# A change to a kernel

A Trainium2 kernel in raw Bass. Each change is traced through the code before it is run; then its result is given, and at the end why.

## The inputs

From the reference program:

~~~python
kernel_name = 'mk_decoder_preln_d2_seqx_r8_81a32a'
~~~

The reference program's inputs, by name, type and shape:

~~~text
x: float32 [4, 512, 128]
ctx_1024: float32 [4, 77, 128]
L0_attn_wq: float32 [128, 1024]
L0_attn_wk: float32 [128, 1024]
L0_attn_wv: float32 [128, 1024]
L0_attn_wo: float32 [1024, 128]
L0_attn_proj: float32 [64, 64]
L0_attn_w1: float32 [128, 512]
L0_attn_b1: float32 [512]
L0_attn_w2: float32 [512, 128]
L0_attn_b2: float32 [128]
L0_attn_g1: float32 [128]
L0_attn_beta1: float32 [128]
L0_attn_g2: float32 [128]
L0_attn_beta2: float32 [128]
L0_xattn_Wq: float32 [128, 128]
L0_xattn_bq: float32 [128]
L0_xattn_Wk: float32 [128, 128]
L0_xattn_bk: float32 [128]
L0_xattn_Wv: float32 [128, 128]
L0_xattn_bv: float32 [128]
L0_ffn_W1: float32 [8, 128, 512]
L0_ffn_b1: float32 [8, 512]
L0_ffn_W2: float32 [8, 512, 128]
L0_ffn_b2: float32 [8, 128]
L0_ffn_Wg: float32 [128, 8]
L0_ffn_bg: float32 [8]
L1_attn_W_in: float32 [128, 512]
L1_attn_conv_w: float32 [256, 1, 4]
L1_attn_conv_b: float32 [256]
L1_attn_W_xproj: float32 [256, 33]
L1_attn_A_log: float32 [256, 16]
L1_attn_D: float32 [256]
L1_attn_W_out: float32 [256, 128]
L1_xattn_Wq: float32 [128, 128]
L1_xattn_Wk: float32 [128, 128]
L1_xattn_Wv: float32 [128, 128]
L1_ffn_Wg: float32 [128, 24]
L1_ffn_W1: float32 [24, 128, 512]
L1_ffn_b1: float32 [24, 512]
L1_ffn_W2: float32 [24, 512, 128]
L1_ffn_b2: float32 [24, 128]
L1_ffn_ln_hid_w: float32 [4, 512]
L1_ffn_ln_hid_b: float32 [4, 512]
L1_ffn_ln_out_w: float32 [128]
L1_ffn_ln_out_b: float32 [128]
~~~

## The kernel

This version passes the check below. Parts that the changes do not touch are left out, as marked.

~~~python
from contextlib import ExitStack
import concourse.bass as bass
from concourse import mybir
F32 = mybir.dt.float32
BF16 = mybir.dt.bfloat16
F32R = mybir.dt.float32r
I32 = mybir.dt.int32
ALU = mybir.AluOpType
ACT = mybir.ActivationFunctionType
AX = mybir.AxisListType
P = 128
def decoder(nc, a, out, stop=None):
    B, S, D = a["x"].shape
    T = S // P
    H, DH = 16, 64
    NPAIR = H * DH // P
    FF = a["L0_attn_w1"].shape[1]
    FC = FF // P
    SK = a["ctx_1024"].shape[1]
    E0 = a["L0_ffn_W1"].shape[0]
    DI = a["L1_attn_conv_w"].shape[0]
    IC = DI // P
    KC = a["L1_attn_conv_w"].shape[2]
    NS = a["L1_attn_A_log"].shape[1]
    NX = 2 * NS + 1
    E1 = a["L1_ffn_W1"].shape[0]
    V1 = DH + 1
    SCALE0 = float(D) ** -0.5
    BIG = 3.0e38
    assert D == P and T == 4 and FC == 4 and NPAIR == 8 and S == 512
    with ExitStack() as ctx:
        def sb(name, shape, dt=F32, at=ctx):
            return at.enter_context(nc.sbuf_tensor(name, shape, dt))
        def sem(name):
            return ctx.enter_context(nc.semaphore(name))
        bank = [ctx.enter_context(nc.psum_tensor(f"bank{i}", [P, 512], F32)) for i in range(8)]
        x_all = sb("x_all", [P, B * T, D])
        u_all = sb("u_all", [P, B * T, D])
# ... lines 39 to 48 left out
        slot_in = [sem(f"slot_in{k}") for k in range(NR)]
# ... lines 50 to 54 left out
        wqk = s1("wqk", [P, 2, H * DH])
        wv = s1("wv", [P, H * DH])
        wo = s1("wo", [P, NPAIR, D])
        w1 = s1("w1", [P, FF])
        w2 = s1("w2", [P, FC, D])
        projd = s1("projd", [P, P])
        b2bc = s1("b2bc", [P, D])
        e0w1 = s1("e0w1", [P, E0, FF])
        e0w2 = s1("e0w2", [P, E0, FC, D])
        e0b2 = s1("e0b2", [E0, D])
        e0wg = s1("e0wg", [P, E0])
        e0bg = s1("e0bg", [P, E0])
        win = s1("win", [P, 2 * DI])
        wxp = s1("wxp", [P, IC, NX])
        wout = s1("wout", [P, IC, D])
        convw = s1("convw", [P, IC, KC])
# ... lines 71 to 74 left out
        kxT = s1("kxT", [P, 2, B * SK])
        sxA = s1("sxA", [P, 2, B * SK])
        sx0 = s1("sx0", [1, B * SK])
        vx = s1("vx", [SK, 2, B, D])
        x_in = two("x_in", [P, T, D])
# ... lines 80 to 84 left out
        xn = two("xn", [P, T, D])
        xh = two("xh", [P, T, D])
        xs = two("xs", [P, T, D])
        xr = two("xr", [P, T, D])
# ... lines 89 to 101 left out
        pd = two("pd", [P, T, SK])
        pp = two("pp", [P, T, SK])
# ... lines 104 to 106 left out
        lg = s1("lg", [P, T, E0])
        oh1 = two("oh1", [P, T, E0])
        oh2 = two("oh2", [P, T, E0])
        key = s1("key", [P, T, E0])
        l2 = s1("l2", [P, T, E0])
        m1 = two("m1", [P, T])
        m2 = two("m2", [P, T])
        mn = two("mn", [P, T])
        g1 = s1("g1", [P, T])
        g2 = two("g2", [P, T])
        comb = two("comb", [P, T, E0])
        xpad = two("xpad", [P, IC, S + KC - 1])
        ssm = two("ssm", [P, T, NX])
        sp_x = two("sp_x", [P, 8, T])
        dB = two("dB", [P, T, NS])
        yT = [kT, big[:, 6:8]]
        stm_f = stm[:].rearrange("p a c k -> p (a c k)")
        atm_f = atm[:].rearrange("p a t d -> p (a t d)")
        def part(flat, n, at, rows=P):
            return flat[0:rows, at:at + n]
        wx = part(stm_f, 6 * D, 0).rearrange("p (a d) -> p a d", a=6)
        ctx_in = part(stm_f, B * D, 6 * D, SK).rearrange("p (b d) -> p b d", b=B)
        bvbc = part(stm_f, D, 6 * D + B * D, SK)
        ctxT = part(atm_f, B * SK, 0)
        wxT = part(atm_f, 3 * D, B * SK).rearrange("p (a d) -> p a d", a=3)
        pT = [part(stm_f, S, q * S, SK) for q in range(2)]
        hmT = [part(stm_f, DI, 2 * S + q * DI, NS) for q in range(2)]
        combT = [part(atm_f, S, q * S, E0) for q in range(2)]
        cT = [part(atm_f, S, q * S, NS) for q in range(2)]
        cv = [eb, big[:, 0:2]]
        xc = [rb, big[:, 2:4]]
# ... lines 138 to 144 stand in the diff
        pre_act = sem("pre_act")
        vec = sem("vec")
        out_done = sem("out_done")
        names = ("var_ready rstd_ready ln_ready lnT_done hT_ready v_done v_act v_dve qk_done phi_parts phi_ready "
                 "kt_done ktm_ready state_done state_ready scores_done st_ready apply_done attn_evac atT_done atT_evac "
                 "y_done ff_done ff_ready sc_done sd_ready p_ready pT_done pT_ready lg_done comb_ready combT_done "
                 "combT_ready up_done up_act up_dve acc_done xz_done xp_ready cv_ready xc_ready sz_ready ssm_done ct_done "
                 "xcT_done xcT_ready ct_ready ssm_ready abs_ready u_ready w_ready l_ready db_ready hm_done hm_ready yt_done "
                 "yt_ready xs_ready xa_ready x_free md_ready me_ready x_kept neg_ready").split()
        in_turn = ("v_done v_act v_dve qk_done phi_parts phi_ready neg_ready kt_done ktm_ready state_done "
                           "state_ready scores_done st_ready apply_done attn_evac atT_done atT_evac ff_done ff_ready up_done "
                           "up_act up_dve acc_done combT_done combT_ready xz_done xp_ready sz_ready cv_ready xc_ready").split()
        s = {n: sem(n) if n in in_turn else [sem(f"{n}_{q}") for q in range(2)] for n in names}
        (var_ready, rstd_ready, ln_ready, lnT_done, hT_ready, v_done, v_act, v_dve, qk_done, phi_parts, phi_ready,
         kt_done, ktm_ready, state_done, state_ready, scores_done, st_ready, apply_done, attn_evac, atT_done, atT_evac,
         y_done, ff_done, ff_ready, sc_done, sd_ready, p_ready, pT_done, pT_ready, lg_done, comb_ready, combT_done,
         combT_ready, up_done, up_act, up_dve, acc_done, xz_done, xp_ready, cv_ready, xc_ready, sz_ready, ssm_done,
         ct_done, xcT_done, xcT_ready, ct_ready, ssm_ready, abs_ready, u_ready, w_ready, l_ready, db_ready, hm_done,
         hm_ready, yt_done, yt_ready, xs_ready, xa_ready, x_free, md_ready, me_ready, x_kept, neg_ready) = [s[n] for n in names]
        VEC_PRE, VEC_STEPS = 2, 190
# ... lines 165 to 171 stand in the diff
        block = ph.enter_context(nc.Block())
# ... lines 173 to 189 stand in the diff
            vec_rows(R_AB1, a["L0_attn_b1"])
            load(rows[R_EB1:R_EB1 + E0 * FC, :], a["L0_ffn_b1"].rearrange("e (c p) -> (e c) p", p=P))
            vec_rows(R_G1, a["L0_attn_g1"])
            vec_rows(R_BE1, a["L0_attn_beta1"])
            vec_rows(R_G2, a["L0_attn_g2"])
            vec_rows(R_BE2, a["L0_attn_beta2"])
            vec_rows(R_BQ, a["L0_xattn_bq"])
            vec_rows(R_BK, a["L0_xattn_bk"])
            vec_rows(R_CB, a["L1_attn_conv_b"])
# ... lines 199 to 223 stand in the diff
                for q in range(2):
                    sp.wait_ge(x_free[q], pr)
                    src = a["x"].rearrange("b (t p) d -> p b t d", p=P)[:, bass.ds(pr * 2 + q, 1), :, :]
                    sp.dma_start(x_in[q][:], src.rearrange("p b t d -> p (b t) d")).then_inc(x_loaded[q], 16)
        @block.gpsimd
        def _(pool):
            nc.gpsimd.memset(ident[:], 0.0).then_inc(consts, 1)
            nc.gpsimd.memset(mask[:], 1.0).then_inc(consts, 1)
            nc.gpsimd.memset(projd[:], 0.0).then_inc(consts, 1)
            pool.wait_ge(consts, 3)
            nc.gpsimd.affine_select(out=ident[:], in_=ident[:], compare_op=ALU.not_equal, fill=1.0, base=0,
                                    pattern=[[-1, P]], channel_multiplier=1)
            for c in (0, 2):
                nc.gpsimd.affine_select(out=mask[:, c * P:(c + 1) * P], in_=mask[:, c * P:(c + 1) * P],
                                        compare_op=ALU.is_ge, fill=0.0, base=0, pattern=[[1, P]],
                                        channel_multiplier=-1)
            nc.gpsimd.iota(iota8i[:], pattern=[[0, T], [1, E0]], base=0, channel_multiplier=0)
            nc.gpsimd.memset(ones_row[:], 1.0)
            nc.gpsimd.memset(half[:], -0.5)
            nc.gpsimd.memset(v_tm[:, :, :, DH:V1], 1.0)
            for q in range(2):
# ... lines 245 to 251 stand in the diff
                    nc.gpsimd.tensor_tensor(dst[:], ve[q][:], half[:], ALU.pow).then_inc(rstd_ready[q], 1)
                for q in range(2):
                    pool.wait_ge(x_loaded[q], at(pr, q, 16, 16))
                    nc.gpsimd.tensor_tensor(xs[q][:], x_in[q][:], b2bc[:].unsqueeze(1).to_broadcast([P, T, D]),
                                            ALU.add).then_inc(xs_ready[q], 1)
                    inverse_root(q, 0, rs[q])
                    inverse_root(q, 1, r2[q])
                for q in range(2):
                    pool.wait_ge(xa_ready[q], pr + 1)
                    pool.wait_ge(xs_ready[q], at(pr, q, 2, 1))
                    nc.gpsimd.tensor_tensor(xs[q][:], xs[q][:], xn[q][:], ALU.add).then_inc(xs_ready[q], 1)
                    inverse_root(q, 2, rs[q])
                for k in range(3, N_POW):
                    for q in range(2):
                        inverse_root(q, k, rs[q])
# ... lines 267 to 273 stand in the diff
                w, j0 = g // 2, 4 * (g % 2)
                for j in range(4):
                    l = tr(bank[g][:, j * P:(j + 1) * P], wqk[:, w, (j0 + j) * P:(j0 + j + 1) * P], ident[:])
                l.then_inc(pre_pe, 1)
            for g in range(4):
                pe.wait_ge(pre_act, 2 + g if g < 2 else 4 + g)
                for j in range(4):
                    l = mm(bank[4 + g % 2][:, j * P:(j + 1) * P], big[:, g, j * P:(j + 1) * P], projd[:],
                           start=True, stop=True)
                l.then_inc(pre_pe, 1)
            for b in range(B):
                l = tr(bank[0][:, b * SK:(b + 1) * SK], ctx_in[:, b, :], ident[0:SK, 0:SK])
            l.then_inc(pre_pe, 1)
            for i, w in enumerate((0, 4, 5)):
                l = tr(bank[1][:, i * P:(i + 1) * P], wx[:, w, :], ident[:])
            l.then_inc(pre_pe, 1)
            pe.wait_ge(pre_act, 11)
            mm(bank[2][:, 0:B * SK], wx[:, 1, :], ctxT[:], start=True, stop=True)
            mm(bank[3][:, 0:B * SK], wxT[:, 1, :], ctxT[:], start=True, stop=True).then_inc(pre_pe, 1)
            for i, w in enumerate((wx[:, 2, :], wxT[:, 2, :])):
                for b in range(B):
                    l = mm(bank[6 + i][0:SK, b * P:(b + 1) * P], ctxT[:, b * SK:(b + 1) * SK], w,
                           start=True, stop=True)
            l.then_inc(pre_pe, 1)
            pe.wait_ge(pre_act, 13)
            mm(bank[0][:, 0:B * SK], wxT[:, 0, :], kxT[:, 0, :], start=True, stop=True)
            mm(bank[1][:, 0:B * SK], wx[:, 3, :], kxT[:, 1, :], start=True, stop=True)
# ... lines 301 to 306 stand in the diff
                def to_features(q, k):
                    pe.wait_ge(ln_ready[q], at(pr, q, N_LN_ALL, k + 1))
                    for t in range(T):
                        l = tr(ps_t[:, t * P:(t + 1) * P], xh[q][:, t, :], ident[:])
                    l.then_inc(lnT_done[q], 1)
                    pe.wait_ge(hT_ready[q], at(pr, q, N_LN, k + 1))
                def down(q, dst, hid, w, n):
                    for t in range(T):
                        for c in range(n):
                            l = mm(dst[:, t * P:(t + 1) * P], hid[:, c, t * P:(t + 1) * P], w[:, c, :],
                                   start=(c == 0), stop=(c == n - 1))
                    l.then_inc(y_done[q], 1)
                def attention(q):
                    to_features(q, LN_ATT)
                    for n in range(2 * T):
                        t, h = n // 2, n % 2
                        if n >= 4:
                            pe.wait_ge((v_act, v_dve)[n % 2], at(pr, ATTENTION + q, 2 * T, q * T + (n - 4) // 2 + 1))
                        mm(four[n % 4][:], hT[q][:, t * P:(t + 1) * P], wv[:, h * 512:(h + 1) * 512],
                           start=True, stop=True).then_inc(v_done, 1)
                    def project(w, j):
                        if j:
                            pe.wait_ge(phi_ready, at(pr, ATTENTION + q, 2 * 2 * NPAIR, q * 2 * NPAIR + (2 * j - 1 + w)))
                        mm((ps_q, ps_k)[w][:], wqk[:, w, j * P:(j + 1) * P], hT[q][:], start=True, stop=True)\
                            .then_inc(qk_done, 1)
                    def scores(j, hh):
                        i, h0 = 2 * j + hh, hh * DH
                        r = slice(h0, h0 + DH)
                        if i == 0:
                            pe.wait_ge(v_act, at(pr, ATTENTION + q, 2 * T, q * T + T))
                            pe.wait_ge(v_dve, at(pr, ATTENTION + q, 2 * T, q * T + T))
# ... lines 338 to 406 left out
                    attn_to_features(NPAIR - 1)
                    pe.wait_ge(atT_evac, at(pr, ATTENTION + q, 2 * NPAIR, q * NPAIR + NPAIR))
                    down(q, y_bank[q], big, wo, NPAIR)
                def ffn(q):
                    to_features(q, LN_FFN)
                    for c in range(FC):
                        mm(four[c][:], w1[:, c * P:(c + 1) * P], hT[q][:], start=True, stop=True).then_inc(ff_done, 1)
                    pe.wait_ge(ff_ready, at(pr, ATTENTION + q, 2 * FC, q * FC + FC))
                    down(q, y_bank[q], big, w2, FC)
                def cross_scores(q, i):
                    to_features(q, (LN_X0, LN_X1)[i])
                    keys = sxA[:, i, :].rearrange("p (b k) -> p b k", b=B)[:, bass.ds(pr * 2 + q, 1), :]\
                        .rearrange("p b k -> p (b k)")
                    for t in range(T):
                        o = ps_s[q][:, t * SK:(t + 1) * SK]
                        l = mm(o, hT[q][:, t * P:(t + 1) * P], keys, start=True, stop=(i == 1))
                        if i == 0:
                            l = mm(o, ones_row[:], sx0[:].rearrange("p (b k) -> p b k", b=B)[:, bass.ds(pr * 2 + q, 1), :]
                                   .rearrange("p b k -> p (b k)"), start=False, stop=True)
                    l.then_inc(sc_done[q], 1)
                def cross_probs(q, i):
                    pe.wait_ge(p_ready[q], at(pr, q, 2, i + 1))
                    if q:
                        pe.wait_ge(pT_ready[0], pr * 2 + (i + 1))
                    for t in range(T):
                        l = tr(ps_t[0:SK, t * P:(t + 1) * P], pp[q][:, t, :], ident[:])
                    l.then_inc(pT_done[q], 1)
                def cross_values(q, i):
                    pe.wait_ge(pT_ready[q], at(pr, q, 2, i + 1))
                    vals = vx[:, i, bass.ds(pr * 2 + q, 1), :].rearrange("p b k -> p (b k)")
                    for t in range(T):
# ... lines 438 to 443 stand in the diff
                    l.then_inc(lg_done[q], 1)
                def experts(q):
                    def up(e):
                        for c in range(FC):
                            if e:
                                pe.wait_ge((up_act, up_dve)[c % 2], at(pr, EXPERTS + q, 2 * 2 * E0, q * 2 * E0 + 2 * (e - 1) + c // 2 + 1))
                            mm(four[(c + 2) % 4][:], e0w1[:, e, c * P:(c + 1) * P], hT[q][:], start=True, stop=True)\
                                .then_inc(up_done, 1)
                    pe.wait_ge(comb_ready[q], pr + 1)
                    for t in range(T):
                        l = tr(ps_t[0:E0, t * P:(t + 1) * P], comb[q][:, t, :], ident[:])
                    l.then_inc(combT_done, 1)
                    up(0)
                    pe.wait_ge(combT_ready, pr * 2 + q + 1)
                    if q:
                        pe.wait_ge(acc_done, pr * (2 * E0) + E0)
                    for t in range(T):
                        l = mm(ps_q[:, t * P:(t + 1) * P], combT[q][:, t * P:(t + 1) * P], e0b2[:], start=True, stop=True)
                    l.then_inc(y_done[q], 1)
                    for e in range(E0):
                        if e + 1 < E0:
                            up(e + 1)
                        pe.wait_ge(up_act, at(pr, EXPERTS + q, 2 * 2 * E0, q * 2 * E0 + 2 * e + 2))
                        pe.wait_ge(up_dve, at(pr, EXPERTS + q, 2 * 2 * E0, q * 2 * E0 + 2 * e + 2))
                        if e:
                            pe.wait_ge(acc_done, at(pr, EXPERTS + q, 2 * E0, q * E0 + e))
                        down(q, (ps_k, ps_q)[e % 2], big[:, 4 * (e % 2):4 * (e % 2) + 4, :], e0w2[:, e], FC)
                def ssm_in(q):
                    to_features(q, LN_SSM)
                    if q:
                        pe.wait_ge(xp_ready, at(pr, STATE_SPACE, 2 * IC, IC))
                        pe.wait_ge(sz_ready, at(pr, STATE_SPACE, 2 * IC, IC))
                    for c in range(4):
                        mm(four[c][:], win[:, c * P:(c + 1) * P], hT[q][:], start=True, stop=True).then_inc(xz_done, 1)
                def ssm_proj(q):
                    pe.wait_ge(xc_ready, at(pr, STATE_SPACE + q, 2 * IC, q * IC + IC))
                    for t in range(T):
                        for c in range(IC):
                            l = mm((ps_x, ps_s[1])[q][:, t * NX:(t + 1) * NX], xc[q][:, c, t * P:(t + 1) * P], wxp[:, c, :],
# ... lines 483 to 491 left out
                    for c in range(IC):
                        l = mm(ps_k[0:NS, :], wxp[:, c, 1 + NS:NX], xc[q][:, c, :], start=(c == 0), stop=(c == IC - 1))
# ... lines 494 to 508 left out
                def ssm_down(q):
                    pe.wait_ge(yt_ready[q], at(pr, q, IC, IC))
                    down(q, y_bank[q], yT[q], wout, IC)
                for q in range(2):
                    attention(q)
                for q in range(2):
                    ffn(q)
                for q in range(2):
                    cross_scores(q, 0)
                for q in range(2):
                    cross_probs(q, 0)
                for q in range(2):
                    cross_values(q, 0)
                for q in range(2):
                    router(q)
                for q in range(2):
                    experts(q)
                for q in range(2):
                    ssm_in(q)
                for q in range(2):
                    ssm_proj(q)
                for q in range(2):
                    ssm_mean(q)
                for q in range(2):
                    ssm_out(q)
                for q in range(2):
                    ssm_down(q)
                for q in range(2):
                    cross_scores(q, 1)
                for q in range(2):
                    cross_probs(q, 1)
                for q in range(2):
                    cross_values(q, 1)
        @block.scalar
        def _(act):
            af = nc.scalar.activation
            n = [0]
# ... lines 546 to 551 stand in the diff
                act.wait_ge(pre_pe, 2 + g)
                pre(af(big[:, g, :], bank[g][:], ACT.Copy))
            for g in range(4):
                act.wait_ge(pre_pe, 6 + g)
                pre(af(wqk[:, g // 2, (g % 2) * 512:(g % 2) * 512 + 512], bank[4 + g % 2][:], ACT.Copy))
            act.wait_ge(pre_pe, 10)
            pre(af(ctxT[:], bank[0][:, 0:B * SK], ACT.Copy))
            act.wait_ge(pre_pe, 11)
            pre(af(wxT[:].rearrange("p a d -> p (a d)"), bank[1][:, 0:3 * D], ACT.Copy))
            act.wait_ge(pre_pe, 12)
            act.wait_ge(pre_act, 1)
            pre(af(kxT[:, 0, :], bank[2][:, 0:B * SK], ACT.Identity, bias=cols[:, R_BK:R_BK + 1]))
            pre(af(kxT[:, 1, :], bank[3][:, 0:B * SK], ACT.Copy))
            act.wait_ge(pre_pe, 13)
            pre(af(vx[:, 1, :, :].rearrange("p b d -> p (b d)"), bank[7][0:SK, :], ACT.Copy))
            act.wait_ge(pre_pe, 14)
            pre(af(sxA[:, 0, :], bank[0][:, 0:B * SK], ACT.Copy))
            pre(af(sxA[:, 1, :], bank[1][:, 0:B * SK], ACT.Copy))
            pre(af(sx0[:], bank[2][0:1, 0:B * SK], ACT.Copy))
            assert n[0] == 17
            with act.Fori(0, B // 2) as pr:
                ps_q, ps_k, ps_s, ps_o, ps_x, ps_t = bank[0], bank[1], bank[2:4], bank[4:6], bank[6], bank[7]
                four, y_bank = (*ps_s, *ps_o), (ps_q, ps_k)
                def features(q, k, g=None, be=None):
                    act.wait_ge(lnT_done[q], at(pr, q, N_LN, k + 1))
                    if g is None:
                        af(hT[q][:], ps_t[:], ACT.Copy).then_inc(hT_ready[q], 1)
                    else:
                        af(hT[q][:], ps_t[:], ACT.Identity, scale=cols[:, g:g + 1], bias=cols[:, be:be + 1])\
                            .then_inc(hT_ready[q], 1)
                def attention(q):
                    features(q, LN_ATT, R_G1, R_BE1)
# ... lines 584 to 587 left out
                    def parts(w, j):
# ... lines 589 to 594 left out
                        af(eb[:, m % 2, :], rb[:, m % 2, :], ACT.Exp, scale=-1.0).then_inc(phi_parts, 1)
# ... lines 596 to 620 left out
                def cross_softmax(q, i):
                    act.wait_ge(sd_ready[q], at(pr, q, 2, i + 1))
                    af(pp[q][:], pd[q][:], ACT.Exp, scale=SCALE0).then_inc(p_ready[q], 1)
                def cross_probs(q, i):
                    act.wait_ge(pT_done[q], at(pr, q, 2, i + 1))
                    af(pT[q][:], ps_t[0:SK, :], ACT.Copy).then_inc(pT_ready[q], 1)
                def router(q):
                    features(q, LN_MOE)
                def router_weights(q):
                    act.wait_ge(md_ready[q], pr + 1)
                    af(g2[q][:], mn[q][:], ACT.Exp).then_inc(me_ready[q], 1)
# ... lines 632 to 661 left out
                def ssm_mean(q):
                    act.wait_ge(abs_ready[q], pr + 1)
                    af(sp_x[q][:, 2, :], sp_x[q][:, 1, :], ACT.Exp).then_inc(u_ready[q], 1)
# ... lines 665 to 708 left out
        def _(dve):
# ... lines 710 to 714 left out
            v.tensor_tensor(vx[:, 0, :, :], bank[6][0:SK, :].rearrange("p (b d) -> p b d", b=B),
                            bvbc[:].unsqueeze(1).to_broadcast([SK, B, D]), ALU.add).then_inc(vec, 1)
            dve.wait_ge(vec, VEC_PRE)
            with dve.Fori(0, B // 2) as pr:
# ... lines 719 to 726 left out
                def over(col, w):
                    return col.unsqueeze(2).to_broadcast([P, T, w])
                def moments(q, src, eps=1e-5):
                    for t in range(T):
                        l = v.bn_stats(st[q][:, t, :], src[:, t, :])
# ... lines 732 to 737 left out
                def normalize(q, dst, src, k):
                    dve.wait_ge(rstd_ready[q], at(pr, q, N_POW, k + 1))
                    for t in range(T):
                        l = v.tensor_scalar(dst[:, t, :], src[:, t, :], mv[q][:, t, 0:1], rs[q][:, t:t + 1],
# ... lines 742 to 807 left out
                def cross_scores(q, i):
                    dve.wait_ge(sc_done[q], at(pr, q, 2, i + 1))
                    sc = ps_s[q][:, 0:T * SK].rearrange("p (t k) -> p t k", t=T)
                    link(v.tensor_reduce(mx[q][:], sc, AX.X, ALU.max))
                    v.tensor_tensor(pd[q][:], sc, over(mx[q][:], SK), ALU.subtract).then_inc(sd_ready[q], 1)
# ... lines 813 to 824 left out
                def router(q):
                    dve.wait_ge(lg_done[q], pr + 1)
                    link(v.tensor_tensor(lg[:], (ps_x, ps_k)[q][:, 0:T * E0].rearrange("p (t e) -> p t e", t=T),
                                         e0bg[:].unsqueeze(1).to_broadcast([P, T, E0]), ALU.add))
                    def argmax(src, top, onehot):
                        link(v.tensor_reduce(top[:], src[:], AX.X, ALU.max))
                        link(v.tensor_tensor(key[:], src[:], over(top[:], E0), ALU.is_equal))
# ... lines 832 to 870 left out
                def ssm_conv(q):
                    for c in range(IC):
                        dve.wait_ge(xp_ready, at(pr, STATE_SPACE + q, 2 * IC, q * IC + c + 1))
                        r = R_CB + c
                        link(v.tensor_scalar(cv[q][:, c, :], xpad[q][:, c, KC - 1:KC - 1 + S], convw[:, c, KC - 1:KC],
                                             cols[:, r:r + 1], ALU.mult, ALU.add))
                        for k in range(KC - 1):
                            l = v.scalar_tensor_tensor(cv[q][:, c, :], xpad[q][:, c, k:k + S], convw[:, c, k:k + 1],
# ... lines 879 to 951 left out
                assert n[0] == VEC_STEPS, n
        ph.close()
        NG = T
        NT = B * T
        TG = B
        CAP = -(-2 * (B * S // NG) // E1)
# ... lines 958 to 964 left out
        assert CS <= RS and EQ * CS <= 512 and NG % 2 == 0
# ... lines 966 to 973 left out
        b224 = sb("b224", [E1, D])
        lnw = sb("lnw", [P, D])
        lnb = sb("lnb", [P, D])
# ... lines 977 to 996 left out
        ob = sb("ob", [P, 2, TG, D])
# ... lines 998 to 1003 left out
        assert NK * D == E1 * RS
        ug_parts = [dT[:].rearrange("p k t -> p (k t)")[:, i * TG * 2 * D:(i + 1) * TG * 2 * D]
# ... lines 1006 to 1012 left out
        TW = NT * E1
        tmp = [hd[:, NT * P + i * TW:NT * P + (i + 1) * TW].rearrange("p (t e) -> p t e", e=E1) for i in range(6)]
# ... lines 1015 to 1028 left out
        (w2_in, k2, uT_done, uT_act, uT_dve, lg2_done, lgd_ready, lge_ready, oh_ready, loc_done, pair_act, pair_dve,
         disp_ready, cT_done, cT_act, cT_dve, pA, evA_act, evA_dve, gt_done, gate_ready, dt_done, dt_act, dt_dve,
         c1_done, hv_ready, hr_ready, ht_ready, pads_ready, w_used, o_ready, r2_ready, vec2, hi_ready, lo_ready,
         hd_used, xpads_ready, hn_ready, hh_ready, yg_ready) = [
             sem(x) for x in names]
        NP2 = NG // 2
# ... lines 1035 to 1040 left out
        assert U_UP % 2 == 0 and U_D2 % 2 == 0 and U_DOWN % 2 == 0 and U_ALL % 2 == 0
        bg = lambda x: x.rearrange("p (b g) d -> p b g d", g=NG)
        block2 = ctx.enter_context(nc.Block())
        @block2.sync
        def _(sp):
            for dst, src in ((b124[:], a["L1_ffn_b1"]), (b224[:], a["L1_ffn_b2"]), (wg24[:], a["L1_ffn_Wg"]),
                             (lnw[:], a["L1_ffn_ln_out_w"].rearrange("(o d) -> o d", o=1).to_broadcast([P, D])),
                             (lnb[:], a["L1_ffn_ln_out_b"].rearrange("(o d) -> o d", o=1).to_broadcast([P, D]))):
                sp.dma_start(dst, src).then_inc(w2_in, 16)
# ... lines 1050 to 1052 left out
            def load(kind, e, k):
                if kind == 0:
                    src, dst = w_dram[0][:, bass.ds(e, 1), :], ring[:, k:k + 1, :]
                else:
                    src = w_dram[1][:, bass.ds(e, 1), :, :].rearrange("p e c d -> p (e c) d")
                    dst = ring[:, k, :].rearrange("p (c d) -> p c d", c=FC)
                sp.dma_start(dst, src).then_inc(slot_in[k], 16)
            for pair in range(NP2):
                for kind in range(2):
                    used, base = ((pA, pair * U_DOWN + U_UP), (w_used, pair * E1))[kind]
                    if pair or kind:
                        before, last = ((w_used, pair * E1), (pA, pair * U_DOWN + U_UP + E1))[kind]
                        for k in range(NR):
                            sp.wait_ge(before, last - NR + k + 1)
                            load(kind, k, k)
                    with sp.Fori(1, NC) as c:
                        for k in range(NR):
                            sp.wait_ge(used, c * NR + (base - NR + k + 1))
                            load(kind, c * NR + k, k)
        @block2.gpsimd
        def _(pool):
# ... lines 1074 to 1089 left out
            with pool.Fori(0, NP2) as pg:
# ... lines 1091 to 1097 left out
                for q in range(E1 // 4):
                    pool.wait_ge((evA_act, evA_dve)[q % 2], pg * (U_ALL // 2) + (U_DOWN + q) // 2 + 1)
                    y = yv[:, :, 2 * q:2 * q + 2, :]
                    g_.tensor_tensor(y, y, gate[:, :, 2 * q:2 * q + 2].unsqueeze(3).to_broadcast([P, 2, 2, D]),
# ... lines 1102 to 1106 left out
        def _(pe):
# ... lines 1108 to 1120 left out
            W = NG * E1
            flat = [x.rearrange("p t e -> p (t e)") for x in (oh1b, oh2b)]
            for which in range(2):
                for t in range(TG):
                    terms = [(tri, which, t)] + [(one, which, p) for p in range(t)]
                    terms += [(one, 0, p) for p in range(TG)] if which else []
                    for i, (m, c, p) in enumerate(terms):
# ... lines 1128 to 1219 left out
                pe.wait_ge(pads_ready, pg + 1)
                for e in range(E1):
                    if e % 4 == 0:
                        ps = bank_a(U_DOWN + e // 4)
                    pe.wait_ge(slot_in[e % NR], (pg * (2 * E1 // NR) + (E1 // NR + e // NR + 1)) * 16)
                    for c in range(FC):
                        l = mm(ps[:, (e % 4) * P:(e % 4 + 1) * P], d2T[:, c, e, :, :],
                               ring[:, e % NR, c * P:(c + 1) * P], start=(c == 0), stop=(c == FC - 1))
                    l.then_inc(w_used, 1)
                    if e % 2:
                        slots_to_rows(2, 0, e // 2)
                pe.wait_ge(yg_ready, pg * (E1 // 4) + E1 // 4)
                for gi in range(2):
                    pe.wait_ge(dt_act, pg * 2 * NK + (3 + gi) * NK // 2)
                    pe.wait_ge(dt_dve, pg * 2 * NK + (3 + gi) * NK // 2)
                    ps = bank[6 + gi]
                    for b in range(TG):
                        o = ps[:, b * P:(b + 1) * P]
                        mm(o, cT24[:, gi, b * P:(b + 1) * P], b224[:], start=True, stop=False)
                        for k in range(NK):
                            l = mm(o, dTs[2 + gi][:, k, b * P:(b + 1) * P], yv[:, gi, k, :], start=False,
                                   stop=(k == NK - 1))
                        if b == TG - 1:
                            l.then_inc(c1_done, 1)
                        if gi == 0:
                            for k in range(b * NK // TG, (b + 1) * NK // TG):
                                slots_to_rows(3, 1, k)
        @block2.scalar
        def _(act):
            af = nc.scalar.activation
            for i in (0, 2):
# ... lines 1251 to 1257 stand in the diff
                def taken(u):
                    act.wait_ge(pA, pg * U_DOWN + u + 1)
                    return bank[u % 4]
                act.wait_ge(r2_ready, 1)
                af(ug_parts[0].bitcast(F32R), bg(u_all[:])[:, :, two, :], ACT.Copy).then_inc(pair_act, 1)
                act.wait_ge(cT_done, pg * 2 + 1)
                af(cT24[:, 0, :], bank[4][0:E1, :], ACT.Copy).then_inc(cT_act, 1)
                for n in range(0, 2 * NQ, 2):
                    gi, q = n // NQ, n % NQ
                    af(xT[:, q * EQ:(q + 1) * EQ, gi, 0:CS],
                       taken(U_DISP + n)[:, 0:EQ * CS].rearrange("p (e s) -> p e s", s=CS), ACT.Copy).then_inc(evA_act, 1)
                def rows(i, gi, k):
                    act.wait_ge(dt_done, pg * 4 * NK + (i * NK + k + 1))
                    dst = dTs[i][:, k, :]
                    af(dst.bitcast(F32R) if i < 3 else dst, bank[4][:], ACT.Copy).then_inc(dt_act, 1)
                for e in range(0, E1, 2):
                    ps = taken(U_UP + e)
                    af(hd2[0:RS, 0, e // 2, :], ps[0:RS, :], ACT.Copy)
                    af(hd2[0:RS, 1, e // 2, :], ps[RS:P, :], ACT.Copy).then_inc(evA_act, 1)
                    if e % 4 == 0:
                        rows(0, 0, e // 2)
                def split(gi, k):
                    m = gi * NK + k
                    if m >= NR_HD:
                        g, kk = divmod(m - NR_HD, NK)
                        if kk == NK - 1:
                            act.wait_ge(c1_done, pg * N_C1 + TG)
                        else:
                            act.wait_ge(hd_used, pg * 2 * (NK - 1) + (g * (NK - 1) + kk + 1))
                    af(hd_parts[:, m % NR_HD, 0, :].bitcast(F32R), hd2[:, gi, k, :], ACT.Copy,
                       scale=gate[:, gi, k:k + 1]).then_inc(hi_ready, 1)
                def hidden_part(m):
# ... lines 1290 to 1295 stand in the diff
                    split(0, k)
                    if k >= 2 and k % 2 == 0:
                        rows(1, 1, k - 2)
                rows(1, 1, NK - 2)
                for k in range(NK):
                    split(1, k)
                    if k % 2 == 0 and 2 <= k < 2 + 2 * TG:
                        hidden_part((k - 2) // 2)
                act.wait_ge(c1_done, pg * N_C1 + 2 * TG)
                for n in range(0, 2 * FC * NQ, 2):
                    gi, c, q = n // (FC * NQ), n // NQ % FC, n % NQ
                    r = gi * FC + c
                    af(d2T[:, c, q * EQ:(q + 1) * EQ, gi, 0:CS],
                       taken(U_D2 + n)[:, 0:EQ * CS].rearrange("p (e s) -> p e s", s=CS), ACT.Relu,
                       scale=lwp[:, r:r + 1], bias=lbp[:, r:r + 1]).then_inc(evA_act, 1)
                    if n < 2 * TG:
                        hidden_part(TG + n // 2)
                def outputs_of_experts(q):
                    act.wait_ge(w_used, pg * E1 + 4 * q + 4)
                    ps = bank[(U_DOWN + q) % 4][:].rearrange("p (k two d) -> p k two d", two=2, d=D)
                    for gi in range(2):
                        for par in range(2):
                            l = af(yv[par * RS:(par + 1) * RS, gi, 2 * q:2 * q + 2, :],
                                   ps[gi * RS:(gi + 1) * RS, :, par, :], ACT.Copy)
                    l.then_inc(evA_act, 1)
                for q in range(E1 // 4):
                    rows(2, 0, 2 * q)
                    if q % 2 == 0:
                        outputs_of_experts(q)
                for k in range(0, NK, 2):
                    rows(3, 1, k)
                for gi in range(2):
                    act.wait_ge(o_ready, pg * 2 + gi + 1)
# ... lines 1329 to 1335 stand in the diff
            n = [0]
            def link0(ins):
                n[0] += 1
                ins.then_inc(vec2, 1)
                dve.wait_ge(vec2, n[0])
            def wide(col, w=E1):
                return col.unsqueeze(2).to_broadcast([P, NT, w])
            for i in (1, 3):
                dve.wait_ge(uT_done, i + 1)
                v.tensor_copy(uT[:, i * 512:(i + 1) * 512], bank[i][:]).then_inc(uT_dve, 1)
            lgs, key, oh1, oh2, ex, l2 = tmp
            m1, m2, n1, n2, e21, ssum, p1, p2, pos1, pos2, k1, k2_, den, t0, t1, t2 = (sv[:, i, :] for i in range(16))
            dve.wait_ge(k2, 4)
            v.tensor_copy(iw[:], iwi)
            v.tensor_copy(ecol[:], eci)
            link0(v.tensor_copy(i24, i24i))
            dve.wait_ge(lg2_done, 1)
            link0(v.tensor_copy(lgs, bank[4][:, 0:NT * E1].rearrange("p (t e) -> p t e", e=E1)))
            def argmax(src, top, idx, onehot):
                link0(v.tensor_reduce(top, src, AX.X, ALU.max))
                link0(v.tensor_tensor(key, src, wide(top), ALU.is_equal))
                link0(v.scalar_tensor_tensor(key, key, -64.0, i24, ALU.mult, ALU.add))
                link0(v.tensor_reduce(idx, key, AX.X, ALU.min))
                link0(v.tensor_tensor(onehot, key, wide(idx), ALU.is_equal))
            argmax(lgs, m1, n1, oh1)
            link0(v.scalar_tensor_tensor(l2, oh1, -BIG, lgs, ALU.mult, ALU.add))
            argmax(l2, m2, n2, oh2)
            v.tensor_copy(oh1b, oh1)
            v.tensor_copy(oh2b, oh2).then_inc(oh_ready, 1)
            v.tensor_tensor(ex, lgs, wide(m1), ALU.subtract)
            v.tensor_tensor(e21, m2, m1, ALU.subtract).then_inc(lgd_ready, 1)
# ... lines 1367 to 1371 left out
            for i, (oh, pos, kp, pr, idx) in enumerate(((oh1, pos1, k1, p1, n1), (oh2, pos2, k2_, p2, n2))):
# ... lines 1373 to 1390 left out
            for i, g in enumerate((p1, p2)):
# ... lines 1392 to 1398 left out
            assert n[0] == VEC2_PRE, n
            n[0] = 0
            with dve.Fori(0, NP2) as pg:
# ... lines 1402 to 1409 left out
                def over(col, w):
                    return col.unsqueeze(2).to_broadcast([P, TG, w])
                def rows(i, gi, k):
                    dve.wait_ge(dt_done, pg * 4 * NK + (i * NK + k + 1))
                    dst = dTs[i][:, k, :]
                    v.tensor_copy(dst.bitcast(F32R) if i < 3 else dst, bank[5][:]).then_inc(dt_dve, 1)
                v.tensor_copy(slp[:], bg(sl[:])[:, :, two, :])
                v.tensor_copy(ftp[:], bg(ft[:])[:, :, two, :])
                v.tensor_copy(lwp[:], cols[:, R_LW:R_LW + NG * FC].rearrange("p (g c) -> p g c", c=FC)[:, two, :]
                              .rearrange("p g c -> p (g c)"))
                v.tensor_copy(lbp[:], cols[:, R_LB:R_LB + NG * FC].rearrange("p (g c) -> p g c", c=FC)[:, two, :]
# ... lines 1421 to 1459 left out
                def moments(src, m):
                    for b, x in enumerate(src):
# ... lines 1462 to 1464 left out
                    for b in range(len(src)):
                        l = v.bn_aggr(mv6[:, b, :], st6[:, b, :])
                    link(l)
                    k = len(src)
# ... lines 1469 to 1504 left out
                for q in range(E1 // 4):
# ... lines 1506 to 1509 left out
                    ps = bank[(U_DOWN + q) % 4][:].rearrange("p (k two d) -> p k two d", two=2, d=D)
# ... lines 1511 to 1517 left out
                for gi in range(2):
# ... lines 1519 to 1528 left out
                    link(v.tensor_tensor(zb, zb, lnw[:].unsqueeze(1).to_broadcast([P, TG, D]), ALU.mult))
                    link(v.tensor_tensor(zb, zb, lnb[:].unsqueeze(1).to_broadcast([P, TG, D]), ALU.add))
                    v.tensor_tensor(ob[:, gi, :, :], zb, bg(x_all[:])[:, :, bass.ds(pg * 2 + gi, 1), :]
                                    .rearrange("p b g d -> p (b g) d"), ALU.add).then_inc(o_ready, 1)
                assert n[0] == VEC2_STEPS, n
# ... lines 1534 to 1549 left out
~~~

## The check

Each version is built for the chip and then run in the instruction-level simulator with its race detector on. The run must end, and the outputs must be finite and agree with the reference within bounds. A version can fail by a data race, a semaphore race, a deadlock, NaN or inf, wrong values, a read of memory that it has not written, or a refusal by the build. The simulator fills memory that was never written with NaN and refuses most reads of bytes that still belong to an earlier tile.

## Change 1, to the kernel above

~~~diff
--- before.py
+++ after.py
@@ -138,7 +138,9 @@
         sz = [qT, big[:, 4:6]]
         yT = [kT, big[:, 6:8]]
         xcT = [v_tm[:, :, 4 * q:4 * q + 4, 0:DH] for q in range(2)]
+        w_first = sem("w_first")
         w_in = sem("w_in")
+        w_late = sem("w_late")
         x_loaded = [sem(f"x_loaded_{q}") for q in range(2)]
         consts = sem("consts")
         pre_pe = sem("pre_pe")
@@ -165,7 +167,7 @@
         N_LN, N_LN_ALL, N_POW, N_Y = 6, 7, 8, 14
         LN_ATT, LN_FFN, LN_X0, LN_MOE, LN_SSM, LN_X1 = range(6)
         Y_WO, Y_FFN, Y_X0, Y_BIAS, Y_E, Y_SSM, Y_X1 = 0, 1, 2, 3, 4, 4 + E0, 5 + E0
-        W_DMAS = 38
+        W_FIRST, W_ATT, W_LATE = 24, 5, 9
         ATTENTION, EXPERTS, STATE_SPACE = 2, 4, 6
         def at(pr, step, n, k):
             return (pr + step) * n + (k - step * n) if step else pr * n + k
@@ -173,17 +175,16 @@
         @block.sync
         def _(sp):
             n = [0]
-            def load(dst, src):
-                sp.dma_start(dst, src).then_inc(w_in, 16)
+            def load(dst, src, done=w_first):
+                sp.dma_start(dst, src).then_inc(done, 16)
                 n[0] += 1
             def vec_rows(r, v):
                 k = v.shape[0] // P
                 load(rows[r:r + k, :], v.rearrange("(c p) -> c p", p=P))
+            load(wqk[:, 0, :], a["L0_attn_wq"])
+            load(wqk[:, 1, :], a["L0_attn_wk"])
             for q in range(2):
                 sp.dma_start(x_in[q][:], a["x"][q].rearrange("(t p) d -> p t d", p=P)).then_inc(x_loaded[q], 16)
-            load(wqk[:, 0, :], a["L0_attn_wq"])
-            load(wqk[:, 1, :], a["L0_attn_wk"])
-            load(wv[:], a["L0_attn_wv"])
             sp.wait_ge(consts, 3)
             load(projd[0:DH, 0:DH], a["L0_attn_proj"])
             load(projd[DH:P, DH:P], a["L0_attn_proj"])
@@ -199,25 +200,11 @@
             vec_rows(R_DS, a["L1_attn_D"])
             load(rows[R_LW:R_LW + 16, :], a["L1_ffn_ln_hid_w"].rearrange("g (c p) -> (g c) p", p=P))
             load(rows[R_LB:R_LB + 16, :], a["L1_ffn_ln_hid_b"].rearrange("g (c p) -> (g c) p", p=P))
-            load(ctx_in[:], a["ctx_1024"].rearrange("b k d -> k b d"))
-            for i, name in enumerate(("L0_xattn_Wq", "L0_xattn_Wk", "L0_xattn_Wv",
-                                      "L1_xattn_Wq", "L1_xattn_Wk", "L1_xattn_Wv")):
-                load(wx[:, i, :], a[name])
-            load(bvbc[:], a["L0_xattn_bv"].rearrange("(o d) -> o d", o=1).to_broadcast([SK, D]))
-            load(b2bc[:], a["L0_attn_b2"].rearrange("(o d) -> o d", o=1).to_broadcast([P, D]))
-            load(wo[:], a["L0_attn_wo"].rearrange("(j p) n -> p j n", p=P))
-            load(w1[:], a["L0_attn_w1"])
-            load(w2[:], a["L0_attn_w2"].rearrange("(c p) n -> p c n", p=P))
-            load(e0w1[:], a["L0_ffn_W1"].rearrange("e d f -> d e f"))
-            load(e0w2[:], a["L0_ffn_W2"].rearrange("e (c p) d -> p e c d", p=P))
-            load(e0b2[:], a["L0_ffn_b2"])
-            load(e0wg[:], a["L0_ffn_Wg"])
-            load(e0bg[:], a["L0_ffn_bg"].rearrange("(o d) -> o d", o=1).to_broadcast([P, E0]))
-            load(win[:], a["L1_attn_W_in"])
-            load(wxp[:], a["L1_attn_W_xproj"].rearrange("(c p) n -> p c n", p=P))
-            load(wout[:], a["L1_attn_W_out"].rearrange("(c p) n -> p c n", p=P))
-            load(convw[:], a["L1_attn_conv_w"].rearrange("(c p) o k -> p c (o k)", p=P))
-            assert n[0] == W_DMAS
+            load(w1[:], a["L0_attn_w1"], w_in)
+            load(w2[:], a["L0_attn_w2"].rearrange("(c p) n -> p c n", p=P), w_in)
+            load(e0w1[:], a["L0_ffn_W1"].rearrange("e d f -> d e f"), w_late)
+            load(e0w2[:], a["L0_ffn_W2"].rearrange("e (c p) d -> p e c d", p=P), w_late)
+            load(win[:], a["L1_attn_W_in"], w_late)
             for k in range(NR):
                 sp.dma_start(ring[:, k, :], a["L1_ffn_W1"][k]).then_inc(slot_in[k], 16)
             with sp.Fori(1, B // 2) as pr:
@@ -245,7 +232,7 @@
                 l = nc.gpsimd.memset(xpad[q][:, :, 0:KC - 1], 0.0)
             l.then_inc(consts, 1)
             pool.wait_ge(consts, 4)
-            pool.wait_ge(w_in, 16 * W_DMAS)
+            pool.wait_ge(w_in, 16 * W_ATT)
             with pool.Fori(0, B // 2) as pr:
                 def inverse_root(q, k, dst):
                     pool.wait_ge(var_ready[q], at(pr, q, N_POW, k + 1))
@@ -267,7 +254,7 @@
         @block.tensor
         def _(pe):
             mm, tr = nc.tensor.matmul, nc.tensor.transpose
-            pe.wait_ge(w_in, 16 * W_DMAS)
+            pe.wait_ge(w_first, 16 * W_FIRST)
             pe.wait_ge(consts, 4)
             tr(bank[7][:, 0:NROWS], rows[:], ident[0:NROWS, 0:NROWS]).then_inc(pre_pe, 1)
             for g in range(4):
@@ -301,6 +288,7 @@
             mm(bank[2][0:1, 0:B * SK], cols[:, R_BQ:R_BQ + 1], kxT[:, 0, :], start=True, stop=True).then_inc(pre_pe, 1)
             pe.wait_ge(pre_act, 17)
             pe.wait_ge(vec, VEC_PRE)
+            pe.wait_ge(w_in, 16 * W_ATT)
             with pe.Fori(0, B // 2) as pr:
                 ps_q, ps_k, ps_s, ps_o, ps_x, ps_t = bank[0], bank[1], bank[2:4], bank[4:6], bank[6], bank[7]
                 four, y_bank = (*ps_s, *ps_o), (ps_q, ps_k)
@@ -438,6 +426,7 @@
                         l = mm(y_bank[q][:, t * P:(t + 1) * P], pT[q][:, t * P:(t + 1) * P], vals, start=True, stop=True)
                     l.then_inc(y_done[q], 1)
                 def router(q):
+                    pe.wait_ge(w_late, 16 * W_LATE)
                     to_features(q, LN_MOE)
                     for t in range(T):
                         l = mm((ps_x, ps_k)[q][:, t * E0:(t + 1) * E0], hT[q][:, t * P:(t + 1) * P], e0wg[:], start=True, stop=True)
@@ -546,6 +535,22 @@
             def pre(ins):
                 n[0] += 1
                 ins.then_inc(pre_act, 1)
+            def load(dst, src, done=w_first):
+                act.dma_start(dst, src).then_inc(done, 16)
+            load(ctx_in[:], a["ctx_1024"].rearrange("b k d -> k b d"))
+            for i, name in enumerate(("L0_xattn_Wq", "L0_xattn_Wk", "L0_xattn_Wv",
+                                      "L1_xattn_Wq", "L1_xattn_Wk", "L1_xattn_Wv")):
+                load(wx[:, i, :], a[name])
+            load(bvbc[:], a["L0_xattn_bv"].rearrange("(o d) -> o d", o=1).to_broadcast([SK, D]))
+            load(b2bc[:], a["L0_attn_b2"].rearrange("(o d) -> o d", o=1).to_broadcast([P, D]), w_in)
+            load(wv[:], a["L0_attn_wv"], w_in)
+            load(wo[:], a["L0_attn_wo"].rearrange("(j p) n -> p j n", p=P), w_in)
+            load(e0b2[:], a["L0_ffn_b2"], w_late)
+            load(e0wg[:], a["L0_ffn_Wg"], w_late)
+            load(e0bg[:], a["L0_ffn_bg"].rearrange("(o d) -> o d", o=1).to_broadcast([P, E0]), w_late)
+            load(wxp[:], a["L1_attn_W_xproj"].rearrange("(c p) n -> p c n", p=P), w_late)
+            load(wout[:], a["L1_attn_W_out"].rearrange("(c p) n -> p c n", p=P), w_late)
+            load(convw[:], a["L1_attn_conv_w"].rearrange("(c p) o k -> p c (o k)", p=P), w_late)
             act.wait_ge(pre_pe, 1)
             pre(af(cols[:], bank[7][:, 0:NROWS], ACT.Copy))
             for g in range(4):
@@ -1251,7 +1256,7 @@
                 act.wait_ge(uT_done, i + 1)
                 af(uT[:, i * 512:(i + 1) * 512], bank[i][:], ACT.Copy).then_inc(uT_act, 1)
             act.wait_ge(lgd_ready, 1)
-            af(tmp[4], tmp[4], ACT.Exp)
+            af(tmp[4], tmp[4], ACT.Exp).then_inc(out_done, 1)
             af(sv[:, 4, :], sv[:, 4, :], ACT.Exp).then_inc(lge_ready, 1)
             with act.Fori(0, NP2) as pg:
                 two = bass.ds(pg * 2, 2)
@@ -1290,6 +1295,7 @@
                     gi, b = m // TG, m % TG
                     act.wait_ge(hn_ready, pg * 2 * TG + m + 1)
                     af(ht_parts[gi][:, 0, b, :].bitcast(F32R), hn[:, m % 2, :], ACT.Copy).then_inc(hh_ready, 1)
+                act.wait_ge(out_done, pg * 32 + 1)
                 act.wait_ge(gate_ready, pg + 1)
                 act.wait_ge(evA_dve, pg * (U_ALL // 2) + U_D2 // 2)
                 for k in range(NK):
@@ -1329,7 +1335,7 @@
                     dst = out.rearrange("b (g p) d -> p b g d", p=P)[:, :, bass.ds(pg * 2 + gi, 1), :]\
                         .rearrange("p b g d -> p (b g) d")
                     act.dma_start(dst, ob[:, gi, :, :]).then_inc(out_done, 16)
-                act.wait_ge(out_done, pg * 32 + 32)
+            act.wait_ge(out_done, 16 * NG + 1)
         @block2.vector
         def _(dve):
             v = nc.vector
~~~

### Trace

1. The diff, hunk by hunk.
- Semaphores `w_first` and `w_late` are added beside `w_in`.
- `W_DMAS = 38` becomes `W_FIRST, W_ATT, W_LATE = 24, 5, 9`.
- Sync: `load` gets a `done` argument; the two `wqk` loads go ahead of the `x_in` loads; `wv` leaves.
- Sync: 17 loads leave the tail. `w1`, `w2` stay with `w_in`; `e0w1`, `e0w2`, `win` stay with `w_late`; the count assert goes.
- Pool: `w_in` wait falls to 16·5 = 80.
- PE: the first wait becomes `w_first` ≥ 384; `w_in` ≥ 80 is added before the loop; `w_late` ≥ 144 is added in `router`.
- ACT: its own `load`, and 17 DMAs at the head of its queue.
- ACT, second block: the `Exp` on `tmp[4]` adds 1 to `out_done`; a wait `pg * 32 + 1` enters the loop body; the end-of-trip wait `pg * 32 + 32` is replaced by one wait `16 * NG + 1` after the loop.

2. Do the three totals match what is issued? `w_in`: `w1`, `w2` on sync; `b2bc`, `wv`, `wo` on ACT. That is 5, or 80. `w_late`: `e0w1`, `e0w2`, `win` on sync; `e0b2`, `e0wg`, `e0bg`, `wxp`, `wout`, `convw` on ACT. That is 9, or 144. The old assert fixed the sum at 38, and each load moved was counted there once, so `w_first` gets 38 − 5 − 9 = 24, or 384. Of these, ACT issues `ctx_in`, six `wx` and `bvbc` (8), and sync issues 16. All three waits ask for exactly the total.

3. Can a wait be met by a partial set of increments? The Trainium skill's DMA page warns that several DMAs in flight on one semaphore can fill an intermediate count early, the part beyond k engines arriving at once. Here each waited value is the whole sum of its semaphore, so no subset reaches it. The two issuing queues need no order between them.

4. Preamble reads on PE: `rows`, `wqk`, `projd`, `ctx_in`, `wx`. The `rows` loads, by `vec_rows` and direct, keep the default `w_first`; `wqk` and `projd` likewise; `ctx_in` and `wx` use ACT's default, again `w_first`. All follow `pe.wait_ge(w_first, 16 * W_FIRST)`. The `projd` load still stands behind `sp.wait_ge(consts, 3)`, so the Pool memset precedes it.

5. DVE reads `bvbc` in the add that also reads `bank[6]`. The wait above that line is left out. PE fills that bank only after its `w_first` wait, and `bvbc` counts in `w_first`; ordering on the bank therefore carries `bvbc` too.

6. Loop reads on PE. `wv` is first used in `attention(0)`, then `wo`, `w1`, `w2`: all in `w_in`, behind the new wait before `Fori`. `cross_scores(q, 0)` and `cross_values` take `sxA`, `sx0`, `vx`, which ACT and DVE made. `e0wg` is first read in `router(0)` after `w_late` ≥ 144. `e0b2`, `e0w1`, `e0w2` in `experts`, `win` in `ssm_in`, `wxp` in `ssm_proj`, `wout` in `ssm_down` come later on the same queue. On later trips the same fixed value holds at once.

7. Do other engines read late weights without a wait of their own? DVE's `router` reads `e0bg` after `lg_done[q]` ≥ pr + 1, raised by PE after its `w_late` wait. `convw` is read after `xp_ready`; the ACT lines that raise it are left out, but PE's `xz_done` products come after `router`. Pool's `b2bc` read follows its own `w_in` ≥ 80. `sx0` and `kxT` are computed, not loaded. No printed line of ACT reads a late weight.

8. Could the late DMAs overwrite bytes in use? Their targets are separate `s1` tensors. The loads into `stm` (`wx`, `ctx_in`, `bvbc`) belong to `w_first`, complete before PE's first `pre_pe`, hence before loop writers of `stm`. ACT's 17 DMAs sit ahead of its first compute wait and wait on nothing, so no cycle forms: PE needs them, and they need no PE.

9. `out_done` now mixes an ACT increment with DMA increments. Trip pg = 0: the wait is 1. No output DMA has been issued then, as both stand later on the same ACT queue, so only the `Exp` can meet it. Trip pg = 1: the wait is 33 = 1 + 2·16, everything issued so far. After the loop: NG = 4, 16·4 + 1 = 65 = 1 + 4·16. Each value again needs every increment.

10. The DMA page advises a dedicated semaphore, zero at first DMA use, with waits at multiples of 16. Here it holds 1 at first use. Does that break the count? Each of these DMAs, issued by ACT, adds 16 to whatever is there, and the advice is not accompanied by a mechanism that fails at an offset of 1. The arithmetic of step 9 stands, but this is a residual risk with the builder.

11. The removed end-of-trip wait protected `ob`. In trip 1 DVE rewrites `ob[:, gi, :, :]`; is the trip 0 DMA finished? ACT passes `out_done` ≥ 33 before `split`, hence before `outputs_of_experts`, whose `evA_act` Pool waits for before its `gate` multiplies. PE then waits `yg_ready` before the output products that raise `c1_done`. DVE's wait at the head of its output section is left out, but its sum needs those products. Its write to `ob` thus follows the DMA. ACT's work ahead of the new wait (`ug_parts`, `cT24`, `xT`, `hd2`, `dTs`) does not name `ob`, a tensor of its own.

12. The trip 1 wait cannot hang: the two DMAs it needs were issued in trip 0. After the loop the 65 keeps the block open until the last store lands. New waits are plain compares with constants or, in one, a `pg` expression, as elsewhere. Semaphores: 30 + 34·2 = 98 from `names`, about 40 in the second block, a dozen others and `NR`; two more should fit in the 256 on the core, of which some are reserved, unless `NR` is large.

13. Forecast: no fault follows from the printed lines. The riskiest new access is DVE's rewrite of `ob` in trip 1, closed by `act.wait_ge(out_done, pg * 32 + 1)` standing before the expert evacuations that it depends on. The left-out waits and the mixed use of `out_done` leave some doubt; the version should pass.

Verdict before the run: it passes the check (chance of passing: 86 in 100).

### Result

The version passed the check.

## Why change 1 passed

A near version deadlocked:

~~~text
DeadlockException: Deadlock detected!
simulate(): machine quiescent with 18 timeline(s) still parked — deadlock:
  core 0 I-128: parked on SemWait { wait: SyncWait { sync_type: semaphore, id: 116, ant_name: Some("var_ready_0"), wait_mode: sem_ge_reg, wait_value: None, wait_reg: Some("Pool_tmp_125") }, receive_overhead_ns: 35 }
  core 0 I-214: parked on SemWait { wait: SyncWait { sync_type: semaphore, id: 106, ant_name: Some("w_first"), wait_mode: sem_ge_imm, wait_value: Some(432), wait_reg: None }, receive_overhead_ns: 12 }
[cut]
~~~

From that version to this one:

~~~diff
--- before.py
+++ after.py
@@ -168,5 +168,5 @@
         LN_ATT, LN_FFN, LN_X0, LN_MOE, LN_SSM, LN_X1 = range(6)
         Y_WO, Y_FFN, Y_X0, Y_BIAS, Y_E, Y_SSM, Y_X1 = 0, 1, 2, 3, 4, 4 + E0, 5 + E0
-        W_FIRST, W_ATT, W_LATE = 27, 5, 8
+        W_FIRST, W_ATT, W_LATE = 24, 5, 9
         ATTENTION, EXPERTS, STATE_SPACE = 2, 4, 6
         def at(pr, step, n, k):
~~~

The version is likeliest to break at its three load totals. One semaphore of 38 DMAs became three, and every wait asks for a whole sum, so a constant above the number of loads issued is never met. The code decides this: `w_in` receives `w1`, `w2`, `b2bc`, `wv`, `wo` (5, or 80); `w_late` receives `e0w1`, `e0w2`, `win`, `e0b2`, `e0wg`, `e0bg`, `wxp`, `wout`, `convw` (9, or 144); the rest is 38 − 5 − 9 = 24, or 384. `W_FIRST, W_ATT, W_LATE = 24, 5, 9` states exactly these.

The near version differed in that line alone, with 27, 5, 8. Its message shows I-214 parked on `w_first` for 432 = 16·27, while the loads supply 384. That is PE's first wait: the name is new in the diff, and `pe.wait_ge(w_first, 16 * W_FIRST)` is the only wait on it. I-128, Pool waiting on `var_ready_0`, is likely downstream.

Its total of 40 also exceeded the 38 loads, and `W_LATE` of 8 would have let `router` pass at 128 of 144, before all late loads had landed (not run: the hang came first).

The other risk, `ob` rewritten in the second trip, is held by `act.wait_ge(out_done, pg * 32 + 1)` before the expert evacuations.

The trace in hindsight. The forecast was right. Step 2 decided it: 24, 5 and 9 recount correctly, and 8 on ACT plus 16 on sync give 24. Step 1 miscounts: 16 loads leave sync's tail, and `wv`, which leaves from the head, makes the 17 that ACT issues; the totals of step 2 do not depend on it. Steps 5, 7 and 11 lean on left-out lines of DVE, ACT and Pool; step 12 on a semaphore count without `NR`. The pass settles for the simulator that the `out_done` offset of 1 in step 10 builds and runs, and that the `ob` order of step 11 holds there; a chip run of that offset is not run.

To carry over. When one load semaphore is split into several, count the DMAs issued to each name on every queue and compare with each wait's constant: too large hangs, too small lets a reader pass early.
